# A change to a kernel

A Trainium2 kernel in raw Bass. Each change is traced through the code before it is run; then its result is given, and at the end why.

## The inputs

From the reference program:

~~~python
kernel_name = 'mk_gnn_preln_d4_gnn_r32_2ffb07'
~~~

The reference program's inputs, by name, type and shape:

~~~text
x: float32 [3125, 64]
src: int32 [103125]
dst: int32 [103125]
edge_type_16: int32 [103125]
edge_type_8: int32 [103125]
edge_weight1: float32 [103125, 1]
node_type_4: int32 [3125]
L0_gnn_weight: float32 [8, 64, 64]
L0_gnn_h_bias: float32 [64]
L0_gnn_loop_weight: float32 [64, 64]
L1_gnn_weight: float32 [16, 64, 64]
L2_gnn_weight1: float32 [64, 64]
L2_gnn_weight2: float32 [64, 64]
L3_gnn_Wk: float32 [4, 64, 64]
L3_gnn_Wq: float32 [4, 64, 64]
L3_gnn_Wv: float32 [4, 64, 64]
L3_gnn_Wa: float32 [4, 64, 64]
L3_gnn_rel_att: float32 [4, 8, 16, 16]
L3_gnn_rel_msg: float32 [4, 8, 16, 16]
L3_gnn_rel_pri: float32 [4, 8]
~~~

## The kernel

This version passes the check below. Parts that the changes do not touch are left out, as marked.

~~~python
from contextlib import ExitStack
import concourse.bass as bass
from concourse import mybir
P = 128
F32 = mybir.dt.float32
F16 = mybir.dt.float16
BF16 = mybir.dt.bfloat16
I32 = mybir.dt.int32
ALU = mybir.AluOpType
ACT = mybir.ActivationFunctionType
AX_X = mybir.AxisListType.X
N = 3125
E = 103125
D = 64
NW = -(-N // P)
NP = NW * P
NB = NW + 1
EC = -(-E // P)
CB = -(-NB // 7) * 7
# ... lines 20 to 26 stand in the diff
G = 16
MAXLOC = float(P)
FLAG = 2.0 ** 100
COLS = 2 * T
AW = 68
WPB = 7
BANK = 512
SCRATCH = 17 * T
ACC_BANKS = -(-NW // WPB)
SW = -(-NW // 2)
AC = SW * P
# ... lines 38 to 43 stand in the diff
EPS = 1e-5
FAR = 1.0e30
def acc_at(w):
    return (w // WPB) * BANK + (w % WPB) * AW
class Steps:
    def __init__(self, engine, sem):
        self.engine, self.sem, self.done, self.at, self.per = engine, sem, 0, None, 0
    def after(self, instruction):
        self.then(instruction)
        self.wait()
    def then(self, instruction):
        instruction.then_inc(self.sem, 1)
        self.done += 1
    def wait(self, but=0):
        now = self.done - but if self.at is None else self.at * self.per + (self.done - but)
        self.engine.wait_ge(self.sem, now)
    def enter(self, index, per, first=0):
        self.at, self.per, self.entered = index, per, self.done
        self.done -= first * per
    def leave(self, turns, first=0):
        assert self.done + first * self.per - self.entered == self.per, (self.done, self.entered, self.per)
        self.at, self.done = None, self.entered + self.per * turns
class Group:
    def __init__(self, turn, half):
        self.turn, self.half, self.n = turn, half, turn * 2 + half
    def next(self):
        return Group(self.turn + self.half, 1 - self.half)
    def prev(self):
        return Group(self.turn - (1 - self.half), 1 - self.half)
    def second(self):
        return isinstance(self.n, int) and self.n == 1
def gnn_kernel(nc, x, src, dst, edge_type_16, edge_type_8, edge_weight1, node_type_4, w0, bias0,
# ... lines 76 to 78 left out
    counts = nc.dram_tensor("counts", [2 * NW, P, AC], F32, kind="Internal").ap()
    table3 = nc.dram_tensor("table3", [NP * R3, 2 * D], F32, kind="Internal").ap()
    records = nc.dram_tensor("records", [T * P, REC], I32, kind="Internal").ap()
# ... lines 82 to 86 left out
    with ExitStack() as ctx:
        def sb(name, shape, dt=F32):
            return ctx.enter_context(nc.sbuf_tensor(name, shape, dt))
        def sem(name):
            return ctx.enter_context(nc.semaphore(name))
        acc = ctx.enter_context(nc.psum_tensor("acc", [P, ACC_BANKS * BANK], F32))
        work = ctx.enter_context(nc.psum_tensor("work", [P, 4 * BANK], F32))
# ... lines 94 to 97 left out
        before = sb("before", [P, P])
        ones = sb("ones", [P, P])
        iota = sb("iota", [P, T])
        iotab = sb("iotab", [P, P], BF16)
        part_i = sb("part_i", [P, 1], I32)
        part = sb("part", [P, 1])
        zeros = sb("zeros", [P, BANK], BF16)
        half = sb("half", [P, 2])
# ... lines 106 to 110 left out
        ends = sb("ends", [1, NB], I32)
# ... lines 112 to 114 left out
        recs = sb("recs", [P, T, REC], I32)
        row8 = sb("row8", [P, T], I32)
        local = sb("local", [P, T])
        winrow = sb("winrow", [P, T])
        acc_off = sb("acc_off", [P, T], I32)
# ... lines 120 to 126 stand in the diff
        scratch = sb("scratch", [P, SCRATCH])
        spos = [0]
# ... lines 129 to 133 left out
        raw_src, raw_dst, raw_t16, raw_t8 = (cut(EC, I32) for _ in range(4))
        raw_w = cut(EC)
        raw_next = cut(EC, I32)
        win_i = cut(EC, I32)
        win = cut(EC)
        isb = cut(EC)
        cum = cut(EC)
        picked = cut(EC)
        pos = cut(EC)
# ... lines 143 to 147 left out
        hT2 = cut(NP)
        cut(NP)
        hm = [cut(NP), cut(NP)]
# ... lines 151 to 158 stand in the diff
        srci = sb("srci", [P, G], I32)
        falls = sb("falls", [P, 1])
# ... lines 161 to 167 stand in the diff
        w1_sb = sb("w1_sb", [P, R1, D])
        loop_sb = sb("loop_sb", [P, D])
# ... lines 170 to 177 left out
        stage_row = [sb(f"stage_row{i}", [P, RB], I32) for i in range(2)]
        stage_rec = [sb(f"stage_rec{i}", [P, RB, REC], I32) for i in range(2)]
        stage_f = [sb(f"stage_f{i}", [P, 2, G]) for i in range(2)]
        spos[0] = 0
# ... lines 182 to 188 stand in the diff
        spos[0] = 0
        rows3 = [cut(G * 2 * D).rearrange("p (g c) -> p g c", c=2 * D) for i in range(2)]
# ... lines 191 to 226 left out
        pool_held, pe_held, dve_held, sp_held, act_held = (sem(f"{e}_held") for e in ("pool", "pe", "dve", "sp", "act"))
# ... lines 228 to 231 left out
        s_falls = sem("s_falls")
# ... lines 233 to 235 left out
        s_sizes = sem("s_sizes")
        s_tiles = sem("s_tiles")
        s_starts = sem("s_starts")
        s_ends = sem("s_ends")
        s_far = sem("s_far")
        s_recst = sem("s_recst")
        s_recout = [sem(f"s_recout{i}") for i in range(2)]
# ... lines 243 to 248 stand in the diff
        s_sortd, s_sortp = sem("s_sortd"), sem("s_sortp")
        s_attp, s_attT, s_relp, s_rel = sem("s_attp"), sem("s_attT"), sem("s_relp"), sem("s_rel")
# ... lines 251 to 255 left out
        class Layer:
            def __init__(self, n):
                self.norm = sem(f"l{n}_norm")
                if n != 2:
# ... lines 260 to 264 left out
                    self.staged = sem(f"l{n}_staged")
                    self.gathered = [sem(f"l{n}_gathered{i}") for i in range(2)]
                if n < 2:
                    self.tile = sem(f"l{n}_tile")
                    self.summed = sem(f"l{n}_summed")
# ... lines 270 to 272 left out
        L = [Layer(n) for n in range(4)]
# ... lines 274 to 284 left out
        HALF_T = T // 2
        ENDS = 3 * BANK + HALF_T
# ... lines 287 to 290 left out
        TURNS = T // (2 * G)
# ... lines 292 to 297 left out
        s_scal, s_hots, s_wides, s_weighed = sem("s_scal"), sem("s_hots"), sem("s_wides"), sem("s_weighed")
        s_counts, s_degrees = sem("s_counts"), sem("s_degrees")
        s_kept = [sem(f"s_kept{i}") for i in range(2)]
        s_taken_acc = sem("s_taken_acc")
# ... lines 302 to 312 stand in the diff
            return (evac[0][:, :], evac[1][:, :], cs[:, :, :].rearrange("p w d -> p (w d)")[:, 0:width], scratch[:, SCRATCH - width:SCRATCH])[w % 4]
        def wait_stored(engine, lay):
            for i in range(4):
                engine.wait_ge(lay.stored[i], 16 * ((NW + 3 - i) // 4))
        def spread_sp(sp):
# ... lines 318 to 321 left out
            with sp.Fori(1, T // G) as n:
                sp.wait_ge(s_hotT, n)
                sp.sem_inc(sp_held, 1)
                sp.dma_start(spread, locals_t[bass.ds(n * G, G), :].rearrange("g e -> (g e)").partition_broadcast(P)).then_inc(s_spread, 16)
# ... lines 326 to 332 left out
        def load_group(sp, g):
            _, starts = nc.values_load_multi_w_load_instructions(
# ... lines 335 to 342 stand in the diff
            sp.dma_start(to[P - 1:P, 0:LASTP - ahead], a[(P - 1) * n + ahead:E].rearrange("(p c) -> p c", p=1)).then_inc(s_edges, 16)
        def late_weights(sp):
# ... lines 345 to 351 left out
            for i in range(2):
                rows = slice(i * D, (i + 1) * D)
                for weights, o, cols in ((wk, wkv_sb, slice(0, D)), (wv, wkv_sb, slice(D, P)), (wq, wq_sb, slice(0, D)), (wa, wa_sb, slice(0, D))):
                    sp.dma_start(o[rows, :, cols], weights.rearrange("(j i) r c -> i r j c", i=2)[i]).then_inc(s_weights3, 16)
            for h in range(H):
                rows = slice(h * HS, (h + 1) * HS)
                sp.dma_start(att[rows, :, h * HS:(h + 1) * HS], rel_att[h].rearrange("r d o -> d r o")).then_inc(s_weights3, 16)
                sp.dma_start(rel3[D + h * HS:D + (h + 1) * HS, :, D + h * HS:D + (h + 1) * HS], rel_msg[h].rearrange("r d o -> d r o")).then_inc(s_weights3, 16)
                sp.dma_start(pri[rows, :], rel_pri[h].partition_broadcast(HS)).then_inc(s_weights3, 16)
        def types(sp):
            sp.dma_start(types_i[:, 0:N], node_type_4.partition_broadcast(P)).then_inc(s_types, 16)
        def load_blocks(sp):
            sp.wait_ge(L[1].done, 1)
# ... lines 365 to 370 left out
            for n in range(2 * QUADS):
# ... lines 372 to 374 left out
                cols = (SW, NW - SW)[i] * P
# ... lines 376 to 432 left out
        def roots_act(act, k):
# ... lines 434 to 437 left out
            if k == 2:
# ... lines 439 to 443 left out
                for g in range(-(-SW // 4)):
                    n = min(4, SW - 4 * g) * P
                    rows = P if 8 * g + 8 <= NW else D
                    act.wait_ge(s_hsTp, g + 1)
                    nc.scalar.activation(hdT[0:rows, g * BANK:g * BANK + n], bank(g % 2)[0:rows, 0:n], ACT.Copy).then_inc(s_hsT, 1)
# ... lines 449 to 466 left out
        def gather_rows(pool, k):
# ... lines 468 to 480 stand in the diff
                    pe.wait_ge(turned_sb, w // 4 - 1)
# ... lines 482 to 484 left out
        def node_pe(pe, k):
            lay = L[k]
            if k > 0:
                pe.wait_ge(s_taken_acc, k)
                pe.wait_ge(L[k - 1].flushed, NW + 1)
# ... lines 490 to 502 left out
                pe.wait_ge(s_weights3, 16 * (W3 + 6))
# ... lines 504 to 520 stand in the diff
        def turn_pairs_pe(pe, lay):
# ... lines 522 to 531 left out
        def pairs_pe(pe, lay):
            pe.wait_ge(lay.turned_sb, -(-SW // 4))
            for p in range(SW):
                many = min(2, NW - 2 * p)
# ... lines 536 to 538 left out
                for c in range(2):
                    for i in range(many):
                        rows = slice(i * D, (i + 1) * D)
                        last = nc.tensor.matmul(made(p, i)[:, c * BANK:(c + 1) * BANK], hT[rows, p * P:(p + 1) * P], w1_sb[rows, c * 8:(c + 1) * 8, :].rearrange("i r o -> i (r o)"), start=True, stop=True)
                        if c == 1:
                            last.then_inc(lay.made, 1)
        def edge_pe(pe, k):
# ... lines 546 to 555 stand in the diff
            last.then_inc(lay.tile, WIDE)
            with pe.Fori(0, TURNS) as it:
                for h in range(2):
                    at = it * (2 * G) + h * G
                    _, needs = nc.values_load_multi_w_load_instructions(
                        need[0:1, bass.ds(at, G)], engines=[pe.engine], min_val=1, max_val=NW,
                        skip_runtime_bounds_check_because="tiles' windows are below NW")
                    for j in range(G):
                        if j % WB == 0:
                            pe.wait_ge(s_wides, it * (2 * G // WB) + ((first + h) * G + j) // WB + 1)
# ... lines 566 to 568 left out
                        for s in range(n_win):
                            last = nc.tensor.matmul(bank(s // 4)[:, s % 4 * P:(s % 4 + 1) * P], wide[(h * G + j) % WIDE][:, s * P:(s + 1) * P], hotb[h][:, j, :],
                                                    start=False, stop=False, skip_group_check=True)
                        last.then_inc(lay.tile, 1)
# ... lines 573 to 582 stand in the diff
        def stop_acc(lay):
            for b in range(ACC_BANKS):
                last = nc.tensor.matmul(acc[:, b * BANK:b * BANK + 1], identb[:, :], zeros[:, 0:1], start=False, stop=True, skip_group_check=True)
# ... lines 586 to 590 left out
        def dense_pe(pe):
            pe.wait_ge(L[2].norm, 1)
            pe.wait_ge(s_taken_acc, 2)
            pe.wait_ge(s_rel, 1)
            for n in range(2 * QUADS):
                g, i = n // 2, n % 2
                many = min(4, NW - 4 * g)
                pe.wait_ge(s_block[i], 16 * (g * 4 + many))
# ... lines 599 to 644 left out
        def four_col(c):
            return four.rearrange("p (t h) -> p t h", h=H)[:, c * HALF_T:(c + 1) * HALF_T, 0]
        def marks_dve(dve, steps):
# ... lines 648 to 654 stand in the diff
            nc.vector.memset(flags[:, :, 0:1], -FLAG)
        def flags_dve(dve, blocks):
            flags = breaks.rearrange("q (n e) -> q n e", e=P)
            for b in blocks:
                dve.wait_ge(s_fourT, b + 1)
                t = evac[b % 2][0:D, 0:BANK // 2].bitcast(BF16).rearrange("q (n e) -> q n e", e=P)
                nc.vector.tensor_tensor(flags[:, 4 * b:4 * b + 4, 1:P], t[:, :, 0:P - 1], t[:, :, 1:P], ALU.subtract).then_inc(s_marked, 1)
        def keys_dve(dve, steps):
# ... lines 663 to 665 left out
            for c in range(2):
                cols = slice(c * HALF_T, (c + 1) * HALF_T)
                nc.vector.tensor_copy(first_b[:, cols], bank(c)[:, 0:HALF_T])
                after(nc.vector.tensor_copy(last_b[:, cols], bank(2 + c)[:, 0:HALF_T]))
            for i, at in ((0, first_b), (1, last_b)):
# ... lines 671 to 676 stand in the diff
            nc.vector.memset(key[:, 0:1], -1.0)
            after(nc.vector.memset(key[:, COLS + 1:COLS + 2], -1.0))
            after(nc.vector.tensor_tensor(joined[:, 0:COLS + 1], key[:, 1:COLS + 2], key[:, 0:COLS + 1], ALU.is_equal))
            after(nc.vector.tensor_scalar(run_breaks, joined[:, 0:COLS], FLAG, -FLAG, ALU.mult, ALU.add))
            for i in range(2):
                at, n = i * 2 * BANK, ends_f[i].shape[1]
# ... lines 683 to 690 left out
        def combine_pe(pe, g):
# ... lines 692 to 694 left out
            for w in range(4 * g, min(4 * g + 4, NW)):
                rows, cols = slice(w % 2 * D, (w % 2 + 1) * D), slice(w // 2 * P, (w // 2 + 1) * P)
# ... lines 697 to 734 left out
        def table_dve(dve, steps, k):
# ... lines 736 to 738 left out
            for g in range(-(-SW // 4)):
                n = min(4, SW - 4 * g) * P
                rows = P if 8 * g + 8 <= NW else D
# ... lines 742 to 744 left out
        def take_table(engine, lay, parity, width, first=0, end=NW):
            for w in range(first, end):
                if w % 2 != parity and lay is not L[0]:
                    continue
                engine.wait_ge(lay.made, min(w - w % 2 + 2, NW) if lay is L[1] else w + 1)
                if w >= 4:
                    engine.wait_ge(lay.stored[w % 4], 16 * (w // 4))
# ... lines 752 to 757 left out
        def degrees_dve(dve, steps):
# ... lines 759 to 766 left out
            after(nc.vector.tensor_tensor(hd, hs[:, :, :], hist[:, 0, :].unsqueeze(2).broadcast_to([P, NW, D]), ALU.mult))
            dve.sem_inc(L[2].norm, 1)
# ... lines 769 to 790 stand in the diff
                dve.sem_inc(dve_held, 1)
                nc.vector.tensor_scalar(stage_f[g.half][:, 0, :], srci[:, :], -float(k * AC), None, ALU.add).then_inc(s_scal, 1)
                dve.wait_ge(s_scal, g.n * 2 + (first * 2 + 2))
                dve.sem_inc(dve_held, 1)
# ... lines 795 to 801 stand in the diff
                    dve.sem_inc(dve_held, 1)
                    for j in range(b * WB, b * WB + WB):
                        last = nc.vector.tensor_scalar(wide[(g.half * G + j) % WIDE], iotas[:, :], stage_f[g.half][:, 0, j:j + 1], None, ALU.is_equal)
                    last.then_inc(s_wides, 1)
# ... lines 806 to 822 stand in the diff
            for b in range(ACC_BANKS):
                n = min(WPB, NW - WPB * b)
                ws = slice(WPB * b, WPB * b + n)
# ... lines 826 to 833 left out
        def sums2_dve(dve, steps):
# ... lines 835 to 837 left out
            for g in range(QUADS):
# ... lines 839 to 845 left out
                many = min(4, NW - 4 * g)
                cols = slice(g * 2 * P, g * 2 * P + (many + 1) // 2 * P)
                rows = slice(0, P if many > 1 else D)
# ... lines 849 to 1031 left out
            def step(g, first=False, left=2):
                at = bass.ds(g.n * P, P)
                dve.wait_ge(s_picked, g.n + 1)
                dve.sem_inc(dve_held, 1)
                if left > 0:
                    front(g.next())
                dve.wait_ge(lay.gathered[g.half], (g.turn + 1) * (16 * G))
                dve.sem_inc(dve_held, 1)
                nc.vector.tensor_tensor(prod, rows3[g.half][:, :, 0:D], work[:, BANK:3 * BANK].rearrange("p (g d) -> p g d", d=D), ALU.mult).then_inc(s_prod, 1)
                nc.vector.tensor_copy(falls_at[0:D, :], breaks[:, at])
                dve.wait_ge(s_prod, g.n + 1)
                dve.sem_inc(dve_held, 1)
                nc.vector.tensor_reduce(own, prod.rearrange("p g (h d) -> p (g h) d", d=HS), AX_X, ALU.add).then_inc(s_own, 1)
                dve.wait_ge(s_ownT, g.n + 1)
                dve.sem_inc(dve_held, 1)
                steps.then(nc.vector.tensor_tensor_scan(top[0:D, :], falls_at[0:D, :], bank(3)[0:D, 0:P], -FLAG, ALU.add, ALU.max))
                steps.wait()
                dve.sem_inc(dve_held, 1)
                steps.then(nc.vector.tensor_tensor_scan(top[0:D, P - 2::-1], falls_at[0:D, P - 1:0:-1], top[0:D, P - 2::-1], top[0:D, P - 1:P], ALU.add, ALU.max))
                steps.wait()
                dve.sem_inc(dve_held, 1)
                nc.vector.tensor_tensor(gap[0:D, :], bank(3)[0:D, 0:P], top[0:D, :], ALU.subtract).then_inc(s_gap, 1)
                last = nc.vector.tensor_copy(edge_max[:, bass.ds(g.n, 1), :].rearrange("q o c -> q (o c)"), top[0:D, 0:P:P - 1])
                if left == 0:
                    last.then_inc(s_heads, 1)
                separate(g, first)
                dve.wait_ge(s_ex, g.n + 1)
                dve.sem_inc(dve_held, 1)
                nc.vector.tensor_tensor(msg[g.half][:, :, 0:D].rearrange("p g (h d) -> p g h d", d=HS), rows3[g.half][:, :, D:2 * D].rearrange("p g (h d) -> p g h d", d=HS),
                                        msg[g.half][:, :, D:AW].unsqueeze(3).broadcast_to([P, G, H, HS]), ALU.mult).then_inc(s_msg, 1)
                if left > 1:
                    dve.wait_ge(s_msg, g.n + 1)
                    dve.sem_inc(dve_held, 1)
                    stage3(g.next().next())
# ... lines 1066 to 1092 left out
            def step(g, first=False, left=2):
                pe.wait_ge(s_own, g.n + 1)
                pe.sem_inc(pe_held, 1)
                if not first and not g.second():
                    pe.wait_ge(s_split, g.n - 1)
                    pe.sem_inc(pe_held, 1)
                if g.second():
                    pe.wait_ge(s_ex, 1)
                nc.tensor.transpose(bank(3)[0:D, 0:P], own, ident[:, :]).then_inc(s_ownT, 1)
                if left > 0:
                    pick(g.next())
                pe.wait_ge(s_exp, g.n + 1)
                pe.sem_inc(pe_held, 1)
                nc.tensor.transpose(bank(3)[:, 0:D], ex[0:D, :], ident[0:D, 0:D]).then_inc(s_exT, 1)
                if left == 0:
                    spread_max(0, 3 * 4)
                if not first:
                    add(g.prev())
                if left == 0:
                    pe.wait_ge(s_heads, 2)
                    spread_max(3 * 4, G)
# ... lines 1114 to 1144 left out
            def step(g, first=False, left=2):
                act.wait_ge(s_gap, g.n + 1)
                act.sem_inc(act_held, 1)
                nc.scalar.activation(ex[0:D, :], gap[0:D, :], ACT.Exp).then_inc(s_exp, 1)
                act.wait_ge(s_exT, g.n + 1)
                act.sem_inc(act_held, 1)
                nc.scalar.activation(msg[g.half][:, :, D:AW], bank(3)[:, 0:D].rearrange("p (g h) -> p g h", h=H), ACT.Copy).then_inc(s_ex, 1)
                if not first:
                    keep_split(g.prev())
# ... lines 1154 to 1255 left out
        def pipeline(engine, step, steps=None, per=0):
            turns = TURNS
# ... lines 1258 to 1269 left out
        def _(sp):
            sp.wait_ge(s_clear, 1)
            for a, b in ((dst, raw_dst), (src, raw_src), (edge_type_8, raw_t8),
                         (edge_type_16, raw_t16), (edge_weight1.rearrange("e o -> (e o)"), raw_w)):
                load_edges(sp, a, b, EC, 0)
# ... lines 1275 to 1287 stand in the diff
            load_blocks(sp)
            store_table(sp, L[3], table3, R3 * 2 * D)
# ... lines 1290 to 1292 left out
        def _(act):
# ... lines 1294 to 1298 left out
            act.dma_start(loop_sb[0:D, :], loop0).then_inc(s_weights, 16)
            act.wait_ge(s_clear, 3)
            act.dma_start(w0_sb[D:D + 1, :, :], bias0.partition_broadcast(1).unsqueeze(1).broadcast_to([1, R0, D])).then_inc(s_weights, 16)
# ... lines 1302 to 1308 left out
        def _(pool):
            pool.iota(iota_i[:, :], [[1, T]], base=0, channel_multiplier=0).then_inc(s_pool, 1)
            pool.iota(part_i[:, :], [[0, 1]], base=0, channel_multiplier=1).then_inc(s_pool, 1)
# ... lines 1312 to 1329 left out
            pool.wait_ge(s_falls, 1)
# ... lines 1331 to 1333 left out
            with pool.Else():
                pool.dma_start(records[0:EC * P, :].rearrange("(p c) r -> p (c r)", p=P), recs_in[:, :, :].rearrange("p c r -> p (c r)")).then_inc(s_copied, 16)
                pool.wait_ge(s_copied, 16)
            pool.wait_ge(s_far, 16)
            pool.sem_inc(s_sorted, 1)
# ... lines 1339 to 1341 left out
        @block.tensor
# ... lines 1343 to 1356 stand in the diff
                nc.tensor.matmul(work[:, c * BANK:c * BANK + HALF_T], deltab[0:NW, 0:P], geq[0:NW, cols], start=True, stop=True)
                last = nc.tensor.matmul(work[:, (2 + c) * BANK:(2 + c) * BANK + HALF_T], small[0:NW, 4:5].broadcast_to([NW, P]), geq[0:NW, cols], start=True, stop=True)
            last.then_inc(s_tiles, 1)
            pe.wait_ge(s_starts, 2)
# ... lines 1361 to 1372 left out
        def _(dve):
            steps = Steps(dve, s_dve)
            dve.memset(raw_dst[:, LASTP:EC], NW * P).then_inc(s_dve, 1)
            dve.memset(raw_next[:, LASTP - 1:EC], NW * P).then_inc(s_dve, 1)
            for a in (raw_src, raw_t8, raw_t16):
                dve.memset(a[:, LASTP:EC], 0).then_inc(s_dve, 1)
            dve.memset(raw_w[:, LASTP:EC], 0.0).then_inc(s_dve, 1)
# ... lines 1380 to 1407 left out
            norm_dve(dve, steps, 0)
# ... lines 1409 to 1459 stand in the diff
                for p in range(2):
# ... lines 1461 to 1500 left out
                    with dve.Fori(1, EC // (2 * RB)) as it:
                        for h in range(2):
                            dve.wait_ge(s_recout[h], it * (16 * RB) + p * (16 * EC // 2))
# ... lines 1504 to 1509 stand in the diff
                if k < 2:
# ... lines 1511 to 1541 left out
~~~

## The check

Each version is built for the chip and then run in the instruction-level simulator with its race detector on. The run must end, and the outputs must be finite and agree with the reference within bounds. A version can fail by a data race, a semaphore race, a deadlock, NaN or inf, wrong values, a read of memory that it has not written, or a refusal by the build. The simulator fills memory that was never written with NaN and refuses most reads of bytes that still belong to an earlier tile. The race detector takes semaphore waits and drains, with what follows from them, as order. Queue order serves between TensorE's matmuls and transposes, except in the row-tile case below; on another engine it does not order a compute instruction's write after an earlier compute instruction's read, whatever the distance. It also counts as data races, when nothing orders them, two engines on one PSUM bank and 32-partition quadrant, reads included; two matmuls from different row tiles of one tiling mode into one bank and quadrant; and two Pool instructions in which different Q7 cores both read or both write the same 16 partitions, the cores being counted from each operand's start partition. A wait on an engine's compute instruction covers its earlier compute instructions. Most reads of SBUF or PSUM bytes last written under another tensor's name are refused, padding included.

## Change 1, to the kernel above

~~~diff
--- before.py
+++ after.py
@@ -20,7 +20,7 @@
 LASTP = E - (P - 1) * EC
 LASTN = N - (NW - 1) * P
 T = 832
-assert T >= EC + NW and T % 32 == 0
+assert T >= EC + NW and T % 32 == 0 and EC // 32 * 32 < EC < EC // 32 * 32 + 32 and EC % 32 < 16
 REC = 4
 RB = 31
 assert EC % (2 * RB) == 0
@@ -38,6 +38,8 @@
 DW = D + 1
 WIDE = 8
 WB = 4
+RING = 64
+TAIL = EC % 16
 R0, R1, R3 = 8, 16, 8
 NT = 4
 H, HS = 4, 16
@@ -120,7 +122,7 @@
         q_off = sb("q_off", [P, T], I32)
         early = sb("early", [P, 4 * T], I32)
         row16, start_i, need = (early[:, i * T:(i + 1) * T] for i in range(3))
-        weight = early[:, 3 * T:4 * T].bitcast(F32)
+        slot_off = early[:, 3 * T:4 * T]
         iota_i = q_off
         digits = sb("digits", [P, 4 * T])
         keep = [digits[:, i * AC:(i + 1) * AC] for i in range(2)]
@@ -151,8 +153,9 @@
         assert spos[0] <= SCRATCH
         types_i = early[:, 0:NP]
         twice = hm[0].rearrange("p (w c) -> p w c", c=P)
-        kvT = sb("kvT", [P, NP])
-        q_parts = sb("q_parts", [P, 3, NW * D], BF16)
+        kvq = sb("kvq", [P, NP + 3 * NW * D // 2])
+        kvT = kvq[:, 0:NP]
+        q_parts = kvq[:, NP:].bitcast(BF16).rearrange("p (s c) -> p s c", s=3)
         hT = kvT
         totals = sb("totals", [P, CB])
         buckets = sb("buckets", [P, 7])
@@ -161,7 +164,8 @@
         falls_i = sb("falls_i", [1, 1], I32)
         cur = sb("cur", [P, 2])
         small = sb("small", [P, 8])
-        small_i = sb("small_i", [P, 2], I32)
+        small_i = sb("small_i", [P, 6], I32)
+        item_recs = sb("item_recs", [P, 2 * G, REC], I32)
         geq = sb("geq", [P, T])
         deltab = sb("deltab", [P, P])
         w0_sb = sb("w0_sb", [P, R0, D])
@@ -182,7 +186,7 @@
         hot = [cut(G * P).rearrange("p (g d) -> p g d", d=P) for i in range(2)]
         hotb = [cut(G * P // 2, BF16).rearrange("p (g d) -> p g d", d=P) for i in range(2)]
         wide = [cut(AC // 2, BF16) for i in range(WIDE)]
-        ring = kvT[:, 0:2 * G * DW].rearrange("p (h g c) -> p h g c", h=2, c=DW)
+        ring = kvq[:, 0:RING * DW]
         spos[0] = 0
         block_in = [cut(4 * AC).rearrange("p (q c) -> p q c", q=4) for i in range(2)]
         hsT = digits[:, 0:NP]
@@ -243,6 +247,7 @@
         s_unpacked = sem("s_unpacked")
         s_sorted = sem("s_sorted")
         s_recs = [sem(f"s_recs{i}") for i in range(2)]
+        s_rows = [sem(f"s_rows{i}") for i in range(2)]
         s_clear3 = sem("s_clear3")
         s_weights3 = sem("s_weights3")
         s_types = sem("s_types")
@@ -302,11 +307,17 @@
         s_identb = sem("s_identb")
         s_catT = sem("s_catT")
         s_comb, s_added = sem("s_comb"), sem("s_added")
+        def load_rows(sp, g):
+            sp.dma_start(recs[:, bass.ds(g.n * G, G), :], records[bass.ds(g.n * (G * P), G * P), :].rearrange("(j p) r -> p j r", p=P)).then_inc(s_rows[g.half], 16)
         def store_table(sp, lay, table, width):
             rows = table.rearrange("(w p r) d -> w p (r d)", p=P, r=width // table.shape[1])
             for w in range(NW):
                 sp.wait_ge(lay.taken[w % 2], w // 2 + 1)
                 sp.dma_start(rows[w], piece(w, width)).then_inc(lay.stored[w % 4], 16)
+                if lay is L[0] and w == 16:
+                    sp.wait_ge(s_sorted, 1)
+                    for h in range(2):
+                        load_rows(sp, Group(0, h))
         def piece(w, width):
             if width == R0 * D:
                 return evac[w % 2][:, w // 2 % 2 * width:(w // 2 % 2 + 1) * width]
@@ -335,8 +346,7 @@
                 start_i[0:1, bass.ds(g.n * G, G)], engines=[sp.engine], min_val=0, max_val=(T - 1) * P,
                 skip_runtime_bounds_check_because="starts are sums of counts of edges")
             for k in range(G):
-                sp.dma_start(recs[:, bass.ds(g.n * G + k, 1), :].rearrange("p o r -> p (o r)"),
-                             records[bass.ds(starts[k], P), :]).then_inc(s_recs[g.half], 16)
+                sp.dma_start(item_recs[:, g.half * G + k, :], records[bass.ds(starts[k], P), :]).then_inc(s_recs[g.half], 16)
         def load_edges(sp, a, to, n, ahead):
             for rows in (slice(0, 7 * 16), slice(7 * 16, P - 1)):
                 sp.dma_start(to[rows, :], a[rows.start * n + ahead:rows.stop * n + ahead].rearrange("(p c) -> p c", c=n)).then_inc(s_edges, 16)
@@ -468,13 +478,22 @@
             lay = L[k]
             table = (table0, table1)[k]
             wait_stored(pool, lay)
-            with pool.Fori(0, TURNS) as it:
-                for h in range(2):
-                    pool.wait_ge(lay.staged, it * 2 + (h + 1))
+            if k == 0:
+                pool.wait_ge(lay.summed, 1)
+            turns = EC // (RING // G * G)
+            with pool.Fori(0, turns) as it:
+                for q in range(RING // G):
+                    pool.wait_ge(lay.staged, it * (RING // G) + (q + 1))
                     pool.sem_inc(pool_held, 1)
-                    for j in range(G):
-                        pool.indirect_dma_start(ring[:, h, j, 0:D], None, table,
-                                                bass.IndirectOffsetOnAxis(stage_row[h][:, j:j + 1], 0)).then_inc(lay.gathered[h], 16)
+                    gather_group(pool, lay, table, q, G)
+            for n in range(turns * (RING // G), -(-EC // G)):
+                pool.wait_ge(lay.staged, n + 1)
+                gather_group(pool, lay, table, n % (RING // G), min(G, EC - n * G))
+        def gather_group(pool, lay, table, q, many):
+            for j in range(many):
+                at = (q * G + j) * DW
+                pool.indirect_dma_start(ring[:, at:at + D], None, table,
+                                        bass.IndirectOffsetOnAxis(stage_row[q % 2][:, j:j + 1], 0)).then_inc(lay.gathered[q % 2], 16)
         def turn_pe(pe, turned, turned_sb, n_rows, source):
             for w in range(NW):
                 if w % 4 == 0 and w >= 8:
@@ -504,17 +523,28 @@
             if k == 1:
                 pairs_pe(pe, lay)
                 return
+            pe.wait_ge(s_sizes, 1)
+            nc.tensor.matmul(sizes_at(0, 1), falls[:, :], ones[:, 0:1], start=True, stop=True).then_inc(s_tiles, 1)
             for w in range(NW):
                 pe.wait_ge(lay.turned_sb, w // 4 + 1)
                 if w == 0:
                     pe.wait_ge(lay.turned_sb, -(-NW // 4))
+                if w == WPB * (ACC_BANKS - 1):
+                    pe.wait_ge(s_falls, 1)
+                if w == NW - 1:
+                    pe.wait_ge(s_sizes, 2)
+                    nc.tensor.matmul(sizes_at(1, NB), totals[:, 0:NB], ones[:, 0:1], start=True, stop=True).then_inc(s_tiles, 1)
                 if w >= 2:
                     pe.wait_ge(lay.taken[w % 2], w // 2)
                 lhsT = hT[:, w * P:(w + 1) * P]
                 for c in range(R0 * D // BANK):
                     last = nc.tensor.matmul(bank((w % 2) * 2 + c), lhsT, w0_sb[:, c * 8:(c + 1) * 8, :].rearrange("i r o -> i (r o)"), start=True, stop=True)
                 last.then_inc(lay.made, 1)
-                nc.tensor.matmul(acc[:, acc_at(w):acc_at(w) + D], lhsT, loop_sb[:, :], start=False, stop=False, skip_group_check=True)
+                last = nc.tensor.matmul(acc[:, acc_at(w):acc_at(w) + D], lhsT, loop_sb[:, :], start=False, stop=False, skip_group_check=True)
+            last.then_inc(lay.summed, 1)
+        def sizes_at(i, rows):
+            b = ACC_BANKS - 1 if i == 0 else 0
+            return acc[0:rows, b * BANK + WPB * AW + i:b * BANK + WPB * AW + i + 1]
         def clear_acc():
             for b in range(ACC_BANKS):
                 nc.tensor.matmul(acc[:, b * BANK:(b + 1) * BANK], identb[:, :], zeros[:, :], start=True, stop=False, skip_group_check=True)
@@ -546,10 +576,10 @@
             lay = L[k]
             n_win = (SW, NW - SW)[k]
             first = k * 2 * TURNS
-            pe.sem_inc(lay.summed, 1)
             for i in range(2):
                 pe.wait_ge(lay.taken[i], (NW + 1 - i) // 2)
             if k == 1:
+                pe.sem_inc(lay.summed, 1)
                 clear_acc()
             for b in range(4):
                 last = nc.tensor.matmul(bank(b), identb[:, :], zeros[:, :], start=True, stop=False, skip_group_check=True)
@@ -573,10 +603,13 @@
                     _, offs_ = nc.values_load_multi_w_load_instructions(
                         acc_off[0:1, bass.ds(at, G)], engines=[pe.engine], min_val=0, max_val=acc_at(NW - 1),
                         skip_runtime_bounds_check_because="tiles' windows are below NW")
+                    _, slots = nc.values_load_multi_w_load_instructions(
+                        slot_off[0:1, bass.ds(at, G)], engines=[pe.engine], min_val=0, max_val=(RING - 1) * DW,
+                        skip_runtime_bounds_check_because="slots are below RING")
                     pe.wait_ge(s_weighed, it * 2 + (first + h + 1))
                     pe.sem_inc(pe_held, 1)
                     for j in range(G):
-                        last = nc.tensor.matmul(acc[:, bass.ds(offs_[j], DW)], hot[h][:, j, :], ring[:, h, j, :],
+                        last = nc.tensor.matmul(acc[:, bass.ds(offs_[j], DW)], hot[h][:, j, :], ring[:, bass.ds(slots[j], DW)],
                                                 start=False, stop=False, skip_group_check=True)
                     last.then_inc(lay.summed, 1)
             stop_acc(lay)
@@ -648,7 +681,7 @@
             after = steps.after
             for i in range(2):
                 dve.wait_ge(s_kept[i], 2 * 16 * ((NW + 1 - i) // 2))
-            after(nc.vector.tensor_scalar(local[:, :], local[:, :], MAXLOC, None, ALU.min))
+            after(nc.vector.tensor_scalar(local[:, :], local[:, :], MAXLOC, -1.0, ALU.min, ALU.max))
             after(nc.vector.tensor_copy(four.rearrange("p (t h) -> p t h", h=H), local[:, :].unsqueeze(2).broadcast_to([P, T, H])))
             dve.sem_inc(s_four, 1)
             flags = breaks.rearrange("q (n e) -> q n e", e=P)
@@ -671,6 +704,7 @@
                 node = cs[:, :, :].rearrange("p w d -> p (w d)")[:, 0:T]
                 after(nc.vector.scalar_tensor_tensor(node, winrow[:, :], float(P), at[:, :], ALU.mult, ALU.add))
                 after(nc.vector.tensor_scalar(geq[:, :], at[:, :], MAXLOC, None, ALU.is_lt))
+                after(nc.vector.scalar_tensor_tensor(geq[:, :], at[:, :], 0.0, geq[:, :], ALU.is_ge, ALU.mult))
                 after(nc.vector.scalar_tensor_tensor(spans[:, :, i], node, 1.0, geq[:, :], ALU.add, ALU.mult))
             after(nc.vector.tensor_tensor(geq[:, :], first_b[:, :], last_b[:, :], ALU.is_equal))
             after(nc.vector.scalar_tensor_tensor(last_b[:, :], geq[:, :], 512.0, last_b[:, :], ALU.mult, ALU.add))
@@ -769,22 +803,29 @@
         def edge_dve(dve, steps, k):
             lay = L[k]
             first = k * 2 * TURNS
-            rows = (row8, row16)[k]
-            def stage(g):
+            def stage(g, rows=True):
                 ts = bass.ds(g.n * G, G)
                 dve.wait_ge(lay.summed, g.n)
                 dve.sem_inc(dve_held, 1)
                 if k == 0:
+                    if rows:
+                        dve.wait_ge(s_rows[g.half], (g.turn + 1) * 16)
+                        dve.sem_inc(dve_held, 1)
+                        stage_rows(g, k)
                     dve.wait_ge(s_recs[g.half], (g.turn + 1) * (16 * G))
                     dve.sem_inc(dve_held, 1)
-                    nc.vector.tensor_copy(row8[:, ts], recs[:, ts, 0])
-                    nc.vector.tensor_copy(row16[:, ts], recs[:, ts, 1])
-                    nc.vector.tensor_copy(weight[:, ts], recs[:, ts, 2].bitcast(F32))
-                    nc.vector.scalar_tensor_tensor(local[:, ts], winrow[:, ts], -float(P), recs[:, ts, 3], ALU.mult, ALU.add).then_inc(s_unpacked, 1)
+                    new = item_recs[:, g.half * G:(g.half + 1) * G, :]
+                    nc.vector.tensor_copy(row8[:, ts], new[:, :, 0])
+                    nc.vector.tensor_copy(row16[:, ts], new[:, :, 1])
+                    nc.vector.scalar_tensor_tensor(local[:, ts], winrow[:, ts], -float(P), new[:, :, 3], ALU.mult, ALU.add).then_inc(s_unpacked, 1)
                     dve.wait_ge(s_unpacked, g.n + 1)
                     dve.sem_inc(dve_held, 1)
-                nc.vector.tensor_copy(stage_row[g.half][:, 0:G], rows[:, ts]).then_inc(lay.staged, 1)
-            def step(g, left=1):
+                elif rows:
+                    stage_rows(g, k)
+            def slots(g):
+                half_ring = g.turn % 2 if isinstance(g.turn, int) else g.turn & 1
+                return ring[:, bass.ds(half_ring * (2 * G * DW) + g.half * (G * DW), G * DW)].rearrange("p (g c) -> p g c", c=DW)[:, :, 0:D]
+            def step(g, left=1, many=G):
                 ts = bass.ds(g.n * G, G)
                 nc.vector.tensor_scalar(srci[:, :], row16[:, ts], 4, None, ALU.arith_shift_right).then_inc(s_scal, 1)
                 dve.wait_ge(s_scal, g.n * 2 + (first * 2 + 1))
@@ -795,7 +836,7 @@
                 for b in range(G // WB):
                     few = slice(b * WB, b * WB + WB)
                     if b == G // WB // 2 and left:
-                        stage(g.next())
+                        stage(g.next(), many == G)
                     nc.vector.tensor_tensor(hotb[g.half][:, few, :], iotab[:, :].unsqueeze(1).broadcast_to([P, WB, P]),
                                             local[:, bass.ds(g.n * G + b * WB, WB)].unsqueeze(2).broadcast_to([P, WB, P]), ALU.is_equal).then_inc(s_hots, 1)
                     dve.wait_ge(lay.tile, g.n * G + b * WB + WB)
@@ -806,17 +847,23 @@
                     dve.wait_ge(s_hots, g.n * (G // WB) + (first * (G // WB) + b + 1))
                     dve.sem_inc(dve_held, 1)
                     nc.vector.tensor_copy(hot[g.half][:, few, :], hotb[g.half][:, few, :])
-                dve.wait_ge(lay.gathered[g.half], (g.turn + 1) * (16 * G))
+                if many == 0:
+                    dve.sem_inc(s_weighed, 1)
+                    return
+                dve.wait_ge(lay.gathered[g.half], g.turn * (16 * G) + 16 * many)
                 dve.sem_inc(dve_held, 1)
-                nc.vector.tensor_tensor(ring[:, g.half, :, 0:D], ring[:, g.half, :, 0:D], weight[:, ts].unsqueeze(2).broadcast_to([P, G, D]), ALU.mult).then_inc(s_weighed, 1)
-            stage(Group(0, 0))
-            nc.vector.memset(ring[:, :, :, D:DW], 1.0)
+                weight = recs[:, ts, 2].bitcast(F32)
+                nc.vector.tensor_tensor(slots(g), slots(g), weight.unsqueeze(2).broadcast_to([P, G, D]), ALU.mult).then_inc(s_weighed, 1)
+            stage(Group(0, 0), k == 1)
+            nc.vector.memset(ring.rearrange("p (s c) -> p s c", c=DW)[:, :, D:DW], 1.0)
             with dve.Fori(0, TURNS - 1) as it:
                 step(Group(it, 0))
                 step(Group(it, 1))
-            step(Group(TURNS - 1, 0))
-            step(Group(TURNS - 1, 1), left=0)
+            step(Group(TURNS - 1, 0), many=TAIL)
+            step(Group(TURNS - 1, 1), left=0, many=0)
             dve.wait_ge(lay.done, 1)
+        def stage_rows(g, k):
+            nc.vector.tensor_copy(stage_row[g.half][:, 0:G], recs[:, bass.ds(g.n * G, G), k]).then_inc(L[k].staged, 1)
         def update_dve(dve, steps, k):
             after = steps.after
             lay = L[k]
@@ -1275,13 +1322,13 @@
             load_edges(sp, dst, raw_next, EC, 1)
             store_table(sp, L[0], table0, R0 * D)
             sp.wait_ge(s_starts, 1)
-            sp.wait_ge(s_sorted, 1)
             for h in range(2):
                 load_group(sp, Group(0, h))
             with sp.Fori(1, TURNS) as it:
                 for h in range(2):
-                    sp.wait_ge(s_recs[h], it * (16 * G))
+                    sp.wait_ge(s_unpacked, it * 2 + (h - 1))
                     sp.sem_inc(sp_held, 1)
+                    load_rows(sp, Group(it, h))
                     load_group(sp, Group(it, h))
             late_weights(sp)
             store_table(sp, L[1], table1, R1 * D)
@@ -1343,14 +1390,13 @@
         def _(pe):
             pe.wait_ge(s_const, 1)
             node_pe(pe, 0)
+            pe.wait_ge(s_sizes, 3)
+            nc.tensor.matmul(sizes_at(2, NB), before[0:NB, 0:NB], small[0:NB, 0:1], start=True, stop=True).then_inc(s_tiles, 1)
+            pe.wait_ge(s_sizes, 4)
+            nc.tensor.matmul(sizes_at(3, NB), before[0:NB, 0:NB], small[0:NB, 1:2], start=True, stop=True).then_inc(s_tiles, 1)
+            pe.wait_ge(s_sizes, 5)
             for i in range(2):
                 pe.wait_ge(L[0].taken[i], (NW + 1 - i) // 2)
-            pe.wait_ge(s_sizes, 1)
-            nc.tensor.matmul(work[0:1, BANK + 8:BANK + 9], falls[:, :], ones[:, 0:1], start=True, stop=True)
-            nc.tensor.matmul(work[0:NB, BANK:BANK + 1], totals[:, 0:NB], ones[:, 0:1], start=True, stop=True).then_inc(s_tiles, 1)
-            pe.wait_ge(s_sizes, 2)
-            nc.tensor.matmul(work[0:NB, 3 * BANK:3 * BANK + 1], before[0:NB, 0:NB], small[0:NB, 1:2], start=True, stop=True).then_inc(s_tiles, 1)
-            pe.wait_ge(s_sizes, 3)
             nc.tensor.matmul(work[0:1, ENDS:ENDS + NB], small[0:NB, 2:3], ident[0:NB, 0:NB], start=True, stop=True)
             for c in range(2):
                 cols = slice(c * HALF_T, (c + 1) * HALF_T)
@@ -1409,51 +1455,13 @@
             dve.wait_ge(s_edges, 16 * 18)
             after(nc.vector.tensor_tensor(isb, raw_dst, raw_next, ALU.is_gt))
             after(nc.vector.tensor_reduce(falls[:, :], isb, AX_X, ALU.add))
-            after(nc.vector.tensor_scalar(win_i, raw_dst, 7, None, ALU.arith_shift_right))
-            after(nc.vector.tensor_copy(win, win_i))
+            dve.sem_inc(s_sizes, 1)
             nc.vector.scalar_tensor_tensor(recs_in[:, :, 0], raw_src, float(R0), raw_t8, ALU.mult, ALU.add)
             nc.vector.scalar_tensor_tensor(recs_in[:, :, 1], raw_src, float(R1), raw_t16, ALU.mult, ALU.add)
             nc.vector.tensor_copy(recs_in[:, :, 2].bitcast(F32), raw_w)
             after(nc.vector.tensor_copy(recs_in[:, :, 3], raw_dst))
-            for w in range(NB):
-                if w >= 4:
-                    steps.wait(but=3)
-                steps.then(nc.vector.tensor_scalar((isb, cum, picked, pos)[w % 4], win, float(w), None, ALU.is_equal, ALU.add, accum_out=totals[:, w:w + 1]))
-            steps.wait()
-            dve.sem_inc(s_sizes, 1)
             dve.wait_ge(s_tiles, 1)
-            nc.vector.tensor_copy(falls_i[:, :], work[0:1, BANK + 8:BANK + 9]).then_inc(s_falls, 1)
-            after(nc.vector.tensor_copy(small[0:NB, 0:1], work[0:NB, BANK:BANK + 1]))
-            after(nc.vector.tensor_scalar(small_i[0:NB, 0:1], small[0:NB, 0:1], float(P - 1), None, ALU.add))
-            after(nc.vector.tensor_scalar(small_i[0:NB, 1:2], small_i[0:NB, 0:1], 7, None, ALU.arith_shift_right))
-            after(nc.vector.tensor_copy(small[0:NB, 1:2], small_i[0:NB, 1:2]))
-            dve.sem_inc(s_sizes, 1)
-            after(nc.vector.scalar_tensor_tensor(small[0:NB, 4:5], small[0:NB, 1:2], -float(P), small[0:NB, 0:1], ALU.mult, ALU.add))
-            dve.wait_ge(s_tiles, 2)
-            after(nc.vector.tensor_tensor(small[0:NB, 2:3], small[0:NB, 1:2], work[0:NB, 3 * BANK:3 * BANK + 1], ALU.add))
-            after(nc.vector.tensor_scalar(geq[0:NB, :], iota[0:NB, :], small[0:NB, 2:3], None, ALU.is_ge))
-            nc.vector.tensor_scalar(deltab[:, :], part[:, 0:1].broadcast_to([P, P]), float(NW - 1), None, ALU.is_lt)
-            after(nc.vector.tensor_scalar(small[:, 5:6], part[:, :], float(NW - 1), None, ALU.is_lt))
-            after(nc.vector.tensor_tensor(small[0:NB, 4:5], small[0:NB, 4:5], small[0:NB, 5:6], ALU.mult))
-            dve.sem_inc(s_sizes, 1)
-            dve.wait_ge(s_tiles, 3)
-            for c in range(2):
-                cols = slice(c * HALF_T, (c + 1) * HALF_T)
-                nc.vector.tensor_copy(winrow[:, cols], work[:, c * BANK:c * BANK + HALF_T])
-                after(nc.vector.scalar_tensor_tensor(geq[:, cols], iota[:, cols], float(P), work[:, (2 + c) * BANK:(2 + c) * BANK + HALF_T], ALU.mult, ALU.add))
-            after(nc.vector.tensor_copy(start_i[:, :], geq[:, :]))
-            dve.sem_inc(s_starts, 1)
-            nc.vector.tensor_scalar(ends[:, 0:NW - 1], work[0:1, ENDS:ENDS + NW - 1], float(WIDE), None, ALU.add)
-            nc.vector.memset(ends[:, NW - 1:NB], T + WIDE)
-            after(nc.vector.tensor_scalar(need[:, :], winrow[:, :], 1.0, None, ALU.add))
-            dve.sem_inc(s_ends, 1)
-            after(nc.vector.tensor_scalar(geq[:, :], winrow[:, :], float(AW), None, ALU.mult))
-            for b in range(1, ACC_BANKS):
-                after(nc.vector.tensor_scalar(local[:, :], winrow[:, :], float(WPB * b), float(BANK - WPB * AW), ALU.is_ge, ALU.mult))
-                after(nc.vector.tensor_tensor(geq[:, :], geq[:, :], local[:, :], ALU.add))
-            after(nc.vector.tensor_copy(acc_off[:, :], geq[:, :]))
-            after(nc.vector.tensor_scalar(q_off[:, :], winrow[:, :], float(D), None, ALU.mult))
-            dve.sem_inc(s_starts, 1)
+            nc.vector.tensor_copy(falls_i[:, :], sizes_at(0, 1)).then_inc(s_falls, 1)
             dve.wait_ge(s_falls, 1)
             with dve.If(read_falls(dve) > 0):
                 rank = Steps(dve, s_rank)
@@ -1504,6 +1512,57 @@
                             dve.sem_inc(dve_held, 1)
                             nc.vector.tensor_copy(stage_row[h][:, :], pos_i[:, bass.ds(it * (2 * RB) + h * RB, RB)])
                             nc.vector.tensor_copy(stage_rec[h][:, :, :], recs_in[:, bass.ds(it * (2 * RB) + h * RB, RB), :]).then_inc(s_recst, 1)
+            after(nc.vector.tensor_scalar(win_i, raw_dst, 7, None, ALU.arith_shift_right))
+            after(nc.vector.tensor_copy(win, win_i))
+            for w in range(NB):
+                if w >= 4:
+                    steps.wait(but=3)
+                steps.then(nc.vector.tensor_scalar((isb, cum, picked, pos)[w % 4], win, float(w), None, ALU.is_equal, ALU.add, accum_out=totals[:, w:w + 1]))
+            steps.wait()
+            dve.sem_inc(s_sizes, 1)
+            dve.wait_ge(s_rows[0], 16)
+            stage_rows(Group(0, 0), 0)
+            dve.wait_ge(s_tiles, 2)
+            after(nc.vector.tensor_copy(small[0:NB, 0:1], sizes_at(1, NB)))
+            dve.sem_inc(s_sizes, 1)
+            dve.wait_ge(s_tiles, 3)
+            first_at, end_at, first_tile, whole, up, tile_end = (small_i[0:NB, i:i + 1] for i in range(6))
+            nc.vector.tensor_copy(first_at, sizes_at(2, NB))
+            after(nc.vector.tensor_tensor(end_at, small[0:NB, 0:1], sizes_at(2, NB), ALU.add))
+            nc.vector.tensor_scalar(first_tile, first_at, 7, None, ALU.arith_shift_right)
+            nc.vector.tensor_scalar(whole, end_at, 7, None, ALU.arith_shift_right)
+            after(nc.vector.tensor_scalar(up, end_at, float(P - 1), None, ALU.add))
+            after(nc.vector.tensor_scalar(tile_end, up, 7, None, ALU.arith_shift_right))
+            after(nc.vector.tensor_tensor(small[0:NB, 1:2], tile_end, first_tile, ALU.subtract))
+            dve.sem_inc(s_sizes, 1)
+            after(nc.vector.tensor_tensor(small[0:NB, 4:5], whole, tile_end, ALU.subtract))
+            dve.wait_ge(s_tiles, 4)
+            after(nc.vector.tensor_tensor(small[0:NB, 2:3], small[0:NB, 1:2], sizes_at(3, NB), ALU.add))
+            after(nc.vector.tensor_scalar(geq[0:NB, :], iota[0:NB, :], small[0:NB, 2:3], None, ALU.is_ge))
+            nc.vector.tensor_scalar(deltab[:, :], part[:, 0:1].broadcast_to([P, P]), float(NW - 1), None, ALU.is_lt)
+            after(nc.vector.tensor_scalar(small[:, 5:6], part[:, :], float(NW - 1), None, ALU.is_lt))
+            after(nc.vector.scalar_tensor_tensor(small[0:NB, 4:5], small[0:NB, 4:5], float(P), small[0:NB, 5:6], ALU.mult, ALU.mult))
+            dve.sem_inc(s_sizes, 1)
+            dve.wait_ge(s_tiles, 5)
+            for c in range(2):
+                cols = slice(c * HALF_T, (c + 1) * HALF_T)
+                nc.vector.tensor_copy(winrow[:, cols], work[:, c * BANK:c * BANK + HALF_T])
+                after(nc.vector.scalar_tensor_tensor(geq[:, cols], iota[:, cols], float(P), work[:, (2 + c) * BANK:(2 + c) * BANK + HALF_T], ALU.mult, ALU.add))
+            after(nc.vector.tensor_copy(start_i[:, :], geq[:, :]))
+            dve.sem_inc(s_starts, 1)
+            nc.vector.tensor_scalar(ends[:, 0:NW - 1], work[0:1, ENDS:ENDS + NW - 1], float(WIDE), None, ALU.add)
+            nc.vector.memset(ends[:, NW - 1:NB], T + WIDE)
+            after(nc.vector.tensor_scalar(need[:, :], winrow[:, :], 1.0, None, ALU.add))
+            dve.sem_inc(s_ends, 1)
+            after(nc.vector.tensor_scalar(geq[:, :], winrow[:, :], float(AW), None, ALU.mult))
+            for b in range(1, ACC_BANKS):
+                after(nc.vector.tensor_scalar(local[:, :], winrow[:, :], float(WPB * b), float(BANK - WPB * AW), ALU.is_ge, ALU.mult))
+                after(nc.vector.tensor_tensor(geq[:, :], geq[:, :], local[:, :], ALU.add))
+            after(nc.vector.tensor_copy(acc_off[:, :], geq[:, :]))
+            after(nc.vector.tensor_scalar(q_off[:, :], winrow[:, :], float(D), None, ALU.mult))
+            after(nc.vector.tensor_scalar(slot_off, start_i[:, :], 7, RING - 1, ALU.arith_shift_right, ALU.bitwise_and))
+            after(nc.vector.tensor_scalar(slot_off, slot_off, float(DW), None, ALU.mult))
+            dve.sem_inc(s_starts, 1)
             for k in range(3):
                 if k > 0:
                     norm_dve(dve, steps, k)
~~~

### Trace

1. The hunks in order.
- Assert: adds conditions on EC.
- Constants: RING=64, TAIL=6.
- `weight` becomes `slot_off`, a quarter of `early`.
- `kvT` and `q_parts` become views of `kvq`.
- `small_i` widens to 6 columns; `item_recs` is added.
- `ring` becomes 64 slots of 65 columns in `kvq`.
- `s_rows` is added.
- `load_rows` is added, with a `s_sorted` wait inside `store_table` at w == 16.
- `load_group` writes `item_recs`.
- `gather_rows` fills record tiles 0 to 805 in the ring.
- `node_pe` gets count matmuls in `acc` through `sizes_at`, and a `summed` increment.
- `edge_pe` moves its `summed` increment and takes slot indices.
- `local` is clamped below; the key mask is changed.
- `edge_dve` is rewritten.
- SP, PE and DVE main bodies: the tile plan moves behind the sort branch and gets five `s_sizes` steps.

2. Constants. N=3125 gives NW=25, NB=26. EC=806, and 25*32=800 < 806 < 832 with 806%32=6, so the assert holds. T=832 gives TURNS=26 and 52 groups. ACC_BANKS=4, and WPB*AW=476, so `sizes_at(i)` is column 476+i, in the gap past the seventh window of a bank.

3. Space in `kvq`: 3200 + 3*1600/2 = 5600 fp32 columns, the same as before. The ring takes 64*65=4160, inside it but past `kvT` into `q_parts`. Does a gather of layer 0 overwrite `hT` while PE reads it? The pool waits for `lay.summed` ≥ 1, which the last self-loop matmul of `node_pe` increments. The DVE memset of the ones column comes after `s_tiles` 5, later still on PE. For layer 1, `wait_stored` covers all 25 windows, hence all `made`. That closes it.

4. Ring life. An item tile t reads record tile `start >> 7`, which is at most t and lags it by up to about 25. Group n is staged after `lay.summed` ≥ n, meaning groups up to n-2 are consumed (one increment comes from `node_pe` in layer 0, from `edge_pe` in layer 1). Items left are ≥ 16(n-1) and need records ≥ 16n-41. The gather destroys records 16n-64 to 16n-49. No overlap, with 7 tiles to spare.

5. Gather counts. 12 turns of 4 give groups 0 to 47, then n=48, 49, 50 with 16, 16, 6 gathers. DVE for group 50 (turn 25, half 0) waits 25*256+96=6496, and even groups 0 to 48 give 25*256, plus 96. Group 51 has many=0 and only increments `s_weighed`. `stage(51, False)` stages no rows, and the pool expects 51 staged increments: one for each group 0 to 50. Layer 0 gets its first from the early `stage_rows`. These counts match.

6. `stage_row[g.half]` is rewritten for n in step n-1, after step n-2 waited for the gathers that read it. `item_recs` half h is refilled after `s_unpacked` ≥ 2it+h-1: group 2 waits 1, group 3 waits 2, group 51 waits 50, each one the unpacking of group n-2. `s_rows[h]` never has two loads in flight that can be confused, since that unpacking followed the DVE wait for `s_rows` of group n-2. No race here.

7. The handshake on sizes. DVE increments `s_sizes` after `falls` (1), totals (2), copy of sizes (3), tile counts (4), deltas (5). PE waits 1, 2, 3, 4, 5 before the matching matmul. DVE reads bank 3 for falls before PE enters w=21 because of `pe.wait_ge(s_falls, 1)`. After `s_tiles` 2, PE writes only bank 3 and `work` until `s_sizes` 3, while DVE reads bank 0. No collision of engine against engine.

8. Can the wait for `s_sorted` at w == 16 close a cycle? On the sorted path the pool needs `s_falls`, DVE copies and `s_far`, none of which needs table pieces past 16, as far as printed. On the unsorted path, DVE's sort may need PE help whose place in PE's stream is left out (the lines after `pe.wait_ge(s_starts, 2)`). If it stands there, an unsorted draw would hang, since DVE reaches `s_starts` only after the sort. The input order is not printed, so this stays possible only.

9. Now written bits. `clear_acc` zeroes each bank's data with start=True; the later sums into it use start=False. The first added matmul is `nc.tensor.matmul(sizes_at(0, 1), falls..., start=True, stop=True)`, into bank 3, partition 0. The Trainium skill's PSUM page says start (first_mm) clears the bits, not the data, over the whole 2 KiB bank in every 32-partition quadrant written. So bank 3, quadrant 0 is cleared. Windows 21 to 24 are summed into bank 3 only afterwards; their first write overwrites zeros, sets bits, and later ones add. The degree column 64 behaves alike. Harmless.

10. Does the same hold for `sizes_at(1, NB)`? It is issued inside the loop at `w == NW - 1`, w=24, into bank 0 (`b = ... else 0`), column 477, partitions 0 to 25, start=True. By then w=0 to 6 have run `nc.tensor.matmul(acc[:, acc_at(w):acc_at(w) + D], lhsT, loop_sb..., start=False...)` into that bank. Their data, the self-loop sums, sits in bank 0 with bits set. The start=True clears the bits of bank 0 in quadrant 0. `sizes_at(2)` and `sizes_at(3)` clear them again after `node_pe`.

11. Is there a repair before the edges? In `edge_pe`, `clear_acc` runs only for k == 1, and would erase the sums anyway. In `edge_pe(0)` the printed route to `acc` is `matmul(acc[:, bass.ds(offs_[j], DW)], hot..., start=False...)`. For window 0 the first item tile hits columns 0 to 64 with clear bits on partitions 0 to 31: it overwrites the loop term with the first tile's messages and sets the bits; tile 1 adds. Window 6 goes the same way. Partitions 32 to 127 keep their bits and add properly.

12. Extent: 7 windows * 32 partitions = 224 nodes of layer 0 lose their self-loop term, finite but wrong, and neighbours in the next layers take them up. The skill notes that a cleared group raises no error. The old code put these counts in `work`, after the tables were taken, so `acc` was untouched.

13. Remaining places. `slot_off` uses integer shift then and, with max 63*65=4095=(RING-1)*DW, inside the bound. Negative `local` values match no iota. Group 50 multiplies slots 6 to 15 too, holding finite stale tiles from group 46 that no remaining item needs. `first_tile` and its kin are same-quadrant SBUF views, and the sizes read has one PSUM input per instruction.

14. Weighing: the loss of the self-loop sums in bank 0, quadrant 0 is certain on every schedule. The hang of step 8 rests on unseen lines and unsorted input. The forecast is a run that ends with finite, wrong outputs.

Verdict before the run: it gives wrong values (chance of passing: 7 in 100).

### Result

The version failed with a data race.

~~~text
RaceCondition: Single-core race (core 0)
READ(scratch) without proper synchronization with prior op WRITE(scratch) which is DVE instruction #1709, but this READ is only synchronized with DVE instructions through #1708.
Prior Instruction I-12119 : DVE TensorCopy out=[dt.float32@scratch_set+3584:[[14144, 128], [1, 512]]] in=[dt.bfloat16@scratch_set+11776:[[28288, 128], [1, 512]]] 
Current Instruction I-5941 :  PE Matmult out=[dt.float32@acc_set:R[PE_tmp_5939][[2048, 128], [1, 65]]] in=[dt.float32@kvq_set:R[PE_tmp_5935][[5600, 128], [1, 65]], dt.float32@scratch_set+3584:[[14144, 128], [1, 128]]] start_tensor_calc=False stop_tensor_calc=False tile_size=(128, 128) tile_position=(0, 0) 
~~~

## Trying a fix

PE matmul I-5941 reads `scratch` from column 3584 while DVE `TensorCopy` #1709 may still be writing its 512 columns. These are tiles 12 to 15 of `hot[1]`, the fourth `few` of group 51. For other groups the multiply that increments `s_weighed` follows that copy and covers it. With `many=0` the new early return uses `dve.sem_inc(s_weighed, 1)`, which waits for no copy; the last `s_hots` wait covers only through #1708. The repair can put the increment on the last `hot` copy itself, which needs no extra wait. A second fault, found in steps 10 to 12, lies behind it: the `start=True` count matmuls clear written bits over live sums. All four should add onto the zeros of `clear_acc` in their own columns.

~~~diff
--- before.py
+++ after.py
@@ -525,5 +525,5 @@
                 return
             pe.wait_ge(s_sizes, 1)
-            nc.tensor.matmul(sizes_at(0, 1), falls[:, :], ones[:, 0:1], start=True, stop=True).then_inc(s_tiles, 1)
+            nc.tensor.matmul(sizes_at(0, 1), falls[:, :], ones[:, 0:1], start=False, stop=True, skip_group_check=True).then_inc(s_tiles, 1)
             for w in range(NW):
                 pe.wait_ge(lay.turned_sb, w // 4 + 1)
@@ -534,5 +534,5 @@
                 if w == NW - 1:
                     pe.wait_ge(s_sizes, 2)
-                    nc.tensor.matmul(sizes_at(1, NB), totals[:, 0:NB], ones[:, 0:1], start=True, stop=True).then_inc(s_tiles, 1)
+                    nc.tensor.matmul(sizes_at(1, NB), totals[:, 0:NB], ones[:, 0:1], start=False, stop=True, skip_group_check=True).then_inc(s_tiles, 1)
                 if w >= 2:
                     pe.wait_ge(lay.taken[w % 2], w // 2)
@@ -847,7 +847,7 @@
                     dve.wait_ge(s_hots, g.n * (G // WB) + (first * (G // WB) + b + 1))
                     dve.sem_inc(dve_held, 1)
-                    nc.vector.tensor_copy(hot[g.half][:, few, :], hotb[g.half][:, few, :])
+                    last = nc.vector.tensor_copy(hot[g.half][:, few, :], hotb[g.half][:, few, :])
                 if many == 0:
-                    dve.sem_inc(s_weighed, 1)
+                    last.then_inc(s_weighed, 1)
                     return
                 dve.wait_ge(lay.gathered[g.half], g.turn * (16 * G) + 16 * many)
@@ -1392,7 +1392,7 @@
             node_pe(pe, 0)
             pe.wait_ge(s_sizes, 3)
-            nc.tensor.matmul(sizes_at(2, NB), before[0:NB, 0:NB], small[0:NB, 0:1], start=True, stop=True).then_inc(s_tiles, 1)
+            nc.tensor.matmul(sizes_at(2, NB), before[0:NB, 0:NB], small[0:NB, 0:1], start=False, stop=True, skip_group_check=True).then_inc(s_tiles, 1)
             pe.wait_ge(s_sizes, 4)
-            nc.tensor.matmul(sizes_at(3, NB), before[0:NB, 0:NB], small[0:NB, 1:2], start=True, stop=True).then_inc(s_tiles, 1)
+            nc.tensor.matmul(sizes_at(3, NB), before[0:NB, 0:NB], small[0:NB, 1:2], start=False, stop=True, skip_group_check=True).then_inc(s_tiles, 1)
             pe.wait_ge(s_sizes, 5)
             for i in range(2):
~~~

The increment of group 51 now comes with the completion of its last copy, in both layers, and the count of `s_weighed` stays one per group. The four count matmuls no longer clear bits, so the self-loop sums survive. They rely on `clear_acc` having zeroed columns 476 to 479, likely in left-out lines before the loop, since the self-loop matmuls need it too. A later race or wrong value hidden so far remains the main risk; a pass is likelier. Chance of passing: 80 in 100.

The patched version passed the check.

The run confirms both edits together, though not on a chip; neither was tested alone. Moving the increment onto the last copy cures the race without an added wait. That `clear_acc` precedes the counts is a guess at left-out lines. "The last `s_hots` wait covers only through #1708" is false: that wait is DVE's own, after the `wide` instructions and before the copy, and covers the `hotb` instruction; PE is ordered through #1708 by its wait on `s_wides`. Not all four cleared "live sums": `sizes_at(0, 1)` runs before windows 21 to 24.

## Why change 1 failed

The Trainium skill's PSUM page gives the deciding rule: an increment carried out by the sequencer alone may fire while earlier engine work is in flight, whereas one attached to an engine instruction fires on its completion. Before the change, every group ended in the weight multiply, which carried `then_inc(s_weighed, 1)` behind the copies. A chip is exposed too: PE could read the old contents of `hot[1]`. Not run there.

The second fault falls under the same page's zero-region rule: `start=True` clears the written bits of the whole bank in each quadrant written, and the next `start=False` matmul then overwrites. The old counts went to `work`, away from the sums. No run showed this fault alone.

The trace in hindsight. Step 5 fell short. Its counts match, but it says group 51 "has many=0 and only increments `s_weighed`". The group still writes `hotb`, `wide` and `hot` first, and the step does not ask whether that increment covers the last `hot` copy. The neighbouring path, which attaches `then_inc(s_weighed, 1)` to the multiply, showed the contrast.

Step 14 therefore missed a race that the detector reports whatever the values are.

Steps 10 to 12 hold by the zero-region rule. No run shows those wrong values, and the patched version no longer has the fault. It is a second fault, not the reported one. The counts of steps 4 and 5 stand.

To carry over. When a shortened branch drops the instruction that carried a semaphore increment, check what the replacement increment certifies. A bare `sem_inc` does not cover a preceding engine write that no wait or explicit drain has covered.
